# A change to a kernel

A Trainium2 kernel in Tile. Each change is traced through the code before it is run; then its result is given, and at the end why.

## The kernel

This version passes the check below. Parts that the changes do not touch are left out, as marked.

~~~python
import math
from contextlib import ExitStack
import concourse.bass as bass
import concourse.tile as tile
from concourse import mybir
from concourse.ap import dram_disjoint_views
from concourse.masks import make_identity
from concourse._compat import with_exitstack
F32 = mybir.dt.float32
I32 = mybir.dt.int32
AF = mybir.ActivationFunctionType
ALU = mybir.AluOpType
AX = mybir.AxisListType
ROUND = 12582912.0
TWO_PI = 6.283185
EPS = 1e-5
@with_exitstack
def kernel_body(
    ctx: ExitStack,
    tc: tile.TileContext,
    x: bass.AP,
    proj: bass.AP,
    Wq: bass.AP,
    bq: bass.AP,
    Wk: bass.AP,
    bk: bass.AP,
    Wv: bass.AP,
    bv: bass.AP,
    Wo: bass.AP,
    bo: bass.AP,
    W1: bass.AP,
    b1: bass.AP,
    W2: bass.AP,
    b2: bass.AP,
    Wr: bass.AP,
    br: bass.AP,
    out: bass.AP,
):
    nc = tc.nc
    B, L, D = x.shape
    P = 128
    DH, M = proj.shape
    H = D // DH
    NC = L // P
    E, _, FF = W1.shape
    NF = FF // P
    NJ = 32 // DH
    NG = P // 32
    NS = NC + NJ
    class InOrder:
        def __init__(self, engine):
            self.engine = engine
        def __getattr__(self, op):
            def call(*args, **kwargs):
                ins = getattr(self.engine, op)(*args, **kwargs)
                tc.keep_in_program_order(ins)
                return ins
            return call
    pe, act, dve, pool = (InOrder(e) for e in (nc.tensor, nc.scalar, nc.vector, nc.gpsimd))
    const = ctx.enter_context(tc.tile_pool(name="const", bufs=1))
    io = ctx.enter_context(tc.tile_pool(name="io", bufs=2))
    seq = ctx.enter_context(tc.tile_pool(name="seq", bufs=1))
    small = ctx.enter_context(tc.tile_pool(name="small", bufs=2))
    feat = ctx.enter_context(tc.tile_pool(name="feat", bufs=2))
    wpool = ctx.enter_context(tc.tile_pool(name="wpool", bufs=4))
    keep = ctx.enter_context(tc.tile_pool(name="keep", bufs=5))
    slots = ctx.enter_context(tc.tile_pool(name="slots", bufs=3))
    groups = ctx.enter_context(tc.tile_pool(name="groups", bufs=2))
    ps_p = ctx.enter_context(tc.tile_pool(name="ps_p", bufs=1, space=bass.MemoryType.PSUM))
    ps_a = ctx.enter_context(tc.tile_pool(name="ps_a", bufs=1, space=bass.MemoryType.PSUM))
    ps_f = ctx.enter_context(tc.tile_pool(name="ps_f", bufs=3, space=bass.MemoryType.PSUM))
    def mm(*args, **kwargs):
        pe.matmul(*args, **kwargs)
    def tr(*args):
        pe.transpose(*args)
    def abank(name):
        return ps_a.tile([P, 512], F32, tag="a", name=name)
    def fbank(name):
        return ps_f.tile([P, 512], F32, tag="f", name=name)
    def act_copy(dst, src):
        act.activation(dst, src, AF.Identity)
    xs = {}
    def load_x(b):
        t = io.tile([P, NC, D], F32, tag="x", name=f"x_{b}", bufs=3)
        nc.sync.dma_start(out=t, in_=x[b].rearrange("(p c) d -> p c d", c=NC))
        xs[b] = t
    load_x(0)
    wnat = const.tile([P, 4, D], F32, name="wnat")
    for i, w in enumerate((Wq, Wk, Wv, Wo)):
        nc.scalar.dma_start(out=wnat[:, i, :], in_=w)
    ident = const.tile([P, P], F32, name="ident")
    make_identity(nc, ident)
    def column(value, name):
        t = const.tile([P, 1], F32, name=name)
        nc.gpsimd.memset(t, value)
        return t
    magic = column(ROUND, "magic")
    halfpi = column(math.pi / 2, "halfpi")
    eps = column(EPS, "eps")
    mhalf = column(-0.5, "mhalf")
    onehalf = column(1.5, "onehalf")
    mone = column(-1.0, "mone")
    one = column(1.0, "one")
    euler = column(math.e, "euler")
    low = column(-3e38, "low")
    def small_wide(t):
        return t.to_broadcast([P, NC])
    mask = const.tile([P, NJ], F32, name="mask")
    nc.vector.tensor_reduce(
        mask, ident.rearrange("p (g j d) -> p j g d", j=NJ, d=DH), AX.XY, ALU.add
    )
    prep = const.tile([P, M], F32, name="prep")
    for h in range(H):
        nc.sync.dma_start(out=prep[DH * h : DH * (h + 1), :], in_=proj)
    pbd = const.tile([P, NJ * M], F32, name="pbd")
    nc.vector.tensor_tensor(
# ... lines 117 to 121 left out
    cmask = const.tile([P, NJ, D], F32, name="cmask")
# ... lines 123 to 127 left out
    NB = E * NF
    brow = const.tile([NB + 2, P], F32, name="brow")
# ... lines 130 to 132 left out
    b1s = const.tile([E, FF], F32, name="b1s")
    nc.scalar.dma_start(out=b1s, in_=b1)
    bvb = const.tile([P, D], F32, name="bvb")
    nc.gpsimd.dma_start(out=bvb, in_=bv.partition_broadcast(P))
    bob = const.tile([P, D], F32, name="bob")
    nc.gpsimd.dma_start(out=bob, in_=bo.partition_broadcast(P))
    brb = const.tile([P, E], F32, name="brb")
    nc.gpsimd.dma_start(out=brb, in_=br.partition_broadcast(P))
    wr = const.tile([P, E], F32, name="wr")
    nc.gpsimd.dma_start(out=wr, in_=Wr)
    b2s = const.tile([E, D], F32, name="b2s")
    nc.gpsimd.dma_start(out=b2s, in_=b2)
    desc = const.tile([P, NC, E], F32, name="desc")
# ... lines 146 to 156 left out
    gstart = [sum(GROUPS[:i]) for i in range(len(GROUPS))]
    NT = [NC * 2 * n + E - 1 for n in GROUPS]
    zero = const.tile([P, 4 * D], F32, name="zero")
    nc.gpsimd.memset(zero, 0.0)
    ys_d, os_d = [], []
# ... lines 162 to 164 left out
    def clear(i):
        for t0 in range(0, NT[i], 4):
            k = min(4, NT[i] - t0)
            nc.sync.dma_start(
                out=ys_d[i][t0 * P : (t0 + k) * P, :].rearrange("(p k) d -> p (k d)", k=k),
                in_=zero[:, 0 : k * D],
            )
    ones = const.tile([P, P], F32, name="ones")
    nc.gpsimd.memset(ones, 1.0)
    ltri = const.tile([P, P], F32, name="ltri")
# ... lines 175 to 177 left out
    upto = const.tile([P, E, E], F32, name="upto")
# ... lines 179 to 181 left out
    ramp_i = const.tile([P, max(NT)], I32, name="ramp_i")
    nc.gpsimd.iota(ramp_i, pattern=[[1, max(NT)]], base=0, channel_multiplier=0)
    ramp = const.tile([P, max(NT)], F32, name="ramp")
    nc.gpsimd.tensor_copy(ramp, ramp_i)
    own_i = const.tile([P, 1], I32, name="own_i")
    nc.gpsimd.iota(own_i, pattern=[[0, 1]], base=0, channel_multiplier=1)
    own = const.tile([P, 1], F32, name="own")
# ... lines 189 to 192 left out
    wT = const.tile([P, 4, D], F32, name="wT")
# ... lines 194 to 196 left out
    bcol = const.tile([P, NB + 2], F32, name="bcol")
    dve.tensor_copy(bcol, bps[:, 0 : NB + 2])
    scale = 1.0 / (2.0 * math.pi * math.sqrt(DH))
    bqk = const.tile([P, 2], F32, name="bqk")
    dve.tensor_scalar(bqk, bcol[:, NB : NB + 2], scale, None, ALU.mult)
    bdiag = const.tile([P, NF, E * E], F32, name="bdiag")
# ... lines 203 to 206 left out
    nb1s = const.tile([E, FF], F32, name="nb1s")
    nc.vector.tensor_scalar(nb1s, b1s, -1.0, None, ALU.mult)
    tasks = {}
    now = 0
    def at(step, slot, fn):
        assert (step, SLOTS.index(slot)) >= (now, 0), (step, slot)
        tasks.setdefault((step, slot), []).append(fn)
    def run(slot):
        for fn in tasks.pop((now, slot), ()):
            fn()
    def stage(index, name):
        t = wpool.tile([P, FF + NF * D], F32, tag="w", name=name)
        nc.sync.dma_start(out=t, in_=wcat[index].rearrange("o p n -> (o p) n"))
        return t
    shift = const.tile([E, D], F32, name="shift")
    def shifts():
        sps = fbank("sps")
        for e in range(E):
            wst = stage(slice(e, e + 1), f"wsh_{e}")
            for c in range(NF):
                mm(
                    sps[0:E, 0:D],
                    bdiag[:, c, ts(e, E)],
                    wst[:, FF + D * c : FF + D * (c + 1)],
                    start=(e == 0 and c == 0),
                    stop=(e == E - 1 and c == NF - 1),
                )
            yield
        dve.tensor_tensor(shift, sps[0:E, 0:D], b2s, ALU.add)
        yield
    def front_act(p, name):
        r = feat.tile([P, NG * 512], F32, tag="r", name="r" + name)
        act.activation(r, p.rearrange("p g n -> p (g n)"), AF.Identity, bias=magic, scale=1.0)
        return r
    def front_dve(p, r):
        dve.scalar_tensor_tensor(
            r, r, ROUND, p.rearrange("p g n -> p (g n)"), ALU.subtract, ALU.subtract
        )
    def absolute(r, name):
        f = feat.tile([P, 2, NG * 512], F32, tag="f", name="f" + name)
        dve.tensor_scalar(
            f[:, 1, :].bitcast(I32), r.bitcast(I32), 0x7FFFFFFF, None, ALU.bitwise_and
        )
        return f
    def stats(z, mv, chunks):
        st = small.tile([P, NC, 6], F32, tag="st", name="st", bufs=4)
        for c in chunks:
            dve.bn_stats(st[:, c, :], z[:, c, :])
            dve.bn_aggr(mv[:, c, :], st[:, c, :])
    def inverse(mv, eng):
        ve = small.tile([P, NC], F32, tag="ve", name="ve")
        pool.tensor_tensor(ve, mv[:, :, 1], small_wide(eps), ALU.add)
        rs = small.tile([P, NC], F32, tag="rs", name="rs")
        pool.tensor_tensor(rs, ve, small_wide(mhalf), ALU.pow)
        nw = small.tile([P, NC], F32, tag="nw", name="nw")
        eng.tensor_tensor(nw, rs, rs, ALU.mult)
        eng.tensor_tensor(nw, nw, ve, ALU.mult)
        eng.tensor_scalar(nw, nw, mhalf, onehalf, ALU.mult, ALU.add)
        eng.tensor_tensor(rs, rs, nw, ALU.mult)
        nb = small.tile([P, NC], F32, tag="nb", name="nb")
        eng.tensor_tensor(nb, mv[:, :, 0], rs, ALU.mult)
        eng.tensor_tensor(nb, nb, small_wide(mone), ALU.mult)
        return rs, nb
    def normalize(dst, z, rs, nb, eng):
        for c in range(NC):
            eng.tensor_scalar(
                dst[:, c, :], z[:, c, :], rs[:, c : c + 1], nb[:, c : c + 1], ALU.mult, ALU.add
            )
    class Sequence:
        def __init__(self, b):
            self.b = b
            self.g = group_of(b)
        def p_xT(self):
            b = self.b
            self.xt = xs.pop(b)
            if 0 < b < B - 2:
                load_x(b + 2)
            self.ps = fbank(f"xT_ps_{b}")
            for c in range(NC):
                tr(self.ps[:, ts(c)], self.xt[:, c, :], ident)
        def v_xT(self):
            self.xT = seq.tile([P, L], F32, tag="xT", name=f"xT_{self.b}")
            act_copy(self.xT, self.ps)
            self.xb = seq.tile([P, NC, D], F32, tag="xb", name=f"xb_{self.b}", bufs=2)
            pool.tensor_tensor(
                self.xb, self.xt, bob.unsqueeze(1).to_broadcast([P, NC, D]), ALU.add
            )
        def p_qk(self, i):
            self.ps = fbank(f"{'qk'[i]}ps_{self.b}")
            mm(self.ps, wT[:, i, :], self.xT, start=True, stop=True)
        def v_qk(self, i):
            t = seq.tile(
                [P, L], F32, tag="qk"[i] + "T", name=f"{'qk'[i]}T_{self.b}", bufs=2 - i
            )
            if i:
                dve.tensor_scalar(
                    t, self.ps, bcol[:, NB + i : NB + i + 1], scale, ALU.add, ALU.mult
                )
                self.kT = t
            else:
                act.activation(t, self.ps, AF.Identity, bias=bqk[:, 0:1], scale=scale)
                self.qT = t
        def p_v(self):
            self.ps = fbank(f"vps_{self.b}")
            for c in range(NC):
                mm(self.ps[:, ts(c)], self.xT[:, ts(c)], wT[:, 2, :], start=True, stop=True)
        def v_v(self):
            v = seq.tile([P, NC, D], F32, tag="v", name=f"v_{self.b}")
            dve.tensor_tensor(
                v,
                self.ps.rearrange("p (c d) -> p c d", d=D),
                bvb.unsqueeze(1).to_broadcast([P, NC, D]),
                ALU.add,
            )
            self.vm = seq.tile([P, NC, NJ, D], F32, tag="vm", name=f"vm_{self.b}")
# ... lines 322 to 328 left out
        def prepare(self, s0):
            at(s0, "b2", self.p_xT)
            at(s0, "e3", self.v_xT)
            at(s0 + 1, "b2", lambda: self.p_qk(0))
            at(s0 + 1, "e3", lambda: self.v_qk(0))
            at(s0 + 2, "b2", lambda: self.p_qk(1))
            at(s0 + 2, "e3", lambda: self.v_qk(1))
            at(s0 + 2, "b3", self.p_v)
            at(s0 + 3, "e1", self.v_v)
        def prepare_now(self):
            self.p_xT()
            self.v_xT()
            for i in range(2):
                self.p_qk(i)
                self.v_qk(i)
            self.p_v()
            self.v_v()
        def phases(self, i):
            p = ps_p.tile([P, NG, 512], F32, tag="p", name=f"p{'kq'[i >= NC]}_{self.b}_{i}")
            for g in range(NG):
                r0 = 32 * g
                if i < NC:
                    lhs, rhs = self.kT[r0 : r0 + 32, ts(i)], pbd[r0 : r0 + 32, :]
                else:
                    lhs, rhs = pbd[r0 : r0 + 32, ts(i - NC)], self.qT[r0 : r0 + 32, :]
                mm(p[:, g, :], lhs, rhs, start=True, stop=True)
            return p
# ... lines 356 to 383 left out
        def v_kvT(self):
            self.kvs = seq.tile([P, 2 * M], F32, tag="kvs", name=f"kvs_{self.b}")
            dve.tensor_scalar(self.kvs, self.kvT[:, 0 : 2 * M], 1.0 / M, None, ALU.mult)
        def p_kv(self):
            self.kps = fbank(f"kvps_{self.b}")
            for cs in range(2):
                tr(self.kps[:, ts(cs)], self.kvs[:, ts(cs)], ident)
        def v_kv(self):
            self.kv = seq.tile([P, 2, NJ, D], F32, tag="kv", name=f"kv_{self.b}")
            dve.tensor_tensor(
                self.kv,
                self.kps[:, 0 : 2 * M]
                .rearrange("p (s d) -> p s d", s=2)
                .unsqueeze(2)
                .to_broadcast([P, 2, NJ, D]),
                cmask.unsqueeze(1).to_broadcast([P, 2, NJ, D]),
                ALU.mult,
            )
        def v_aT(self):
            self.aT = seq.tile([P, L], F32, tag="aT", name=f"aT_{self.b}")
            act_copy(self.aT, self.oT)
        def p_z(self):
            self.zps = fbank(f"zps_{self.b}")
            for c in range(NC):
                mm(self.zps[:, ts(c)], self.aT[:, ts(c)], wT[:, 3, :], start=True, stop=True)
        def v_z(self):
            self.z = seq.tile([P, NC, D], F32, tag="z", name=f"z_{self.b}")
            dve.tensor_tensor(
                self.z, self.zps.rearrange("p (c d) -> p c d", d=D), self.xb, ALU.add
            )
            self.mv = small.tile([P, NC, 2], F32, tag="mv", name=f"mv_{self.b}")
            stats(self.z, self.mv, range(NC))
        def v_y(self):
            rs, nb = inverse(self.mv, self.side)
            self.y = keep.tile([P, NC, D], F32, tag="y", name=f"y_{self.b}", bufs=3)
            normalize(self.y, self.z, rs, nb, self.side)
        def p_yT(self):
            self.yps = fbank(f"yT_ps_{self.b}")
            for c in range(NC):
                tr(self.yps[:, ts(c)], self.y[:, c, :], ident)
        def v_yT(self):
            self.yT = seq.tile([P, L], F32, tag="yT", name=f"yT_{self.b}")
            act_copy(self.yT, self.yps)
        def p_route(self):
            self.lps = fbank(f"lps_{self.b}")
            for c in range(NC):
                mm(
                    self.lps[:, E * c : E * (c + 1)], self.yT[:, ts(c)], wr,
                    start=True, stop=True,
                )
        def v_route(self):
            shape = [P, NC, E]
            lg = small.tile(shape, F32, tag="lg", name=f"lg_{self.b}")
            dve.tensor_tensor(
                lg,
                self.lps[:, 0 : NC * E].rearrange("p (c e) -> p c e", e=E),
                brb.unsqueeze(1).to_broadcast(shape),
                ALU.add,
            )
            self.lg = lg
            self.m1, oh1 = self.first_max(lg, 1)
            self.oh = (oh1,)
        def first_max(self, src, n):
            shape = [P, NC, E]
            def wide(a):
                return a.unsqueeze(2).to_broadcast(shape)
            m = small.tile([P, NC], F32, tag=f"m{n}", name=f"m{n}_{self.b}")
            dve.tensor_reduce(m, src, AX.X, ALU.max)
            q = small.tile(shape, F32, tag=f"q{n}", name=f"q{n}_{self.b}")
            dve.tensor_tensor(q, src, wide(m), ALU.is_equal)
            dve.tensor_tensor(q, q, desc, ALU.mult)
            qm = small.tile([P, NC], F32, tag=f"qm{n}", name=f"qm{n}_{self.b}")
            dve.tensor_reduce(qm, q, AX.X, ALU.max)
            oh = keep.tile(shape, F32, tag=f"oh{n}", name=f"oh{n}_{self.b}")
            dve.tensor_tensor(oh, q, wide(qm), ALU.is_equal)
            return m, oh
        def v_second(self):
            b, eng = self.b, self.side
            shape = [P, NC, E]
            def wide(a):
                return a.unsqueeze(2).to_broadcast(shape)
            def stile(tag):
                return small.tile(shape, F32, tag=tag, name=f"{tag}_{b}")
            def col(tag):
                return small.tile([P, NC], F32, tag=tag, name=f"{tag}_{b}")
            (oh1,), m1 = self.oh, self.m1
            l2 = stile("l2")
            dve.scalar_tensor_tensor(l2, oh1, -3e38, self.lg, ALU.mult, ALU.add)
            m2, oh2 = self.first_max(l2, 2)
            self.oh = (oh1, oh2)
            self.chosen = small.tile(shape, F32, tag="chosen", name=f"chosen_{b}")
            eng.tensor_tensor(self.chosen, oh1, oh2, ALU.add)
            self.before = small.tile([P, NC + 1, E], F32, tag="before", name=f"before_{b}")
            if self.g.members:
                eng.tensor_copy(self.before[:, 0, :], self.g.members[-1].before[:, NC, :])
            else:
                eng.memset(self.before[:, 0, :], 0.0)
            for c in range(NC):
                eng.tensor_tensor(
                    self.before[:, c + 1, :], self.before[:, c, :], self.chosen[:, c, :], ALU.add
                )
            self.g.members.append(self)
            self.w = keep.tile([P, 2, NC], F32, tag="w", name=f"w_{b}")
            d = col("d")
            pool.tensor_tensor(d, m2, m1, ALU.subtract)
            pool.tensor_tensor(d, small_wide(euler), d, ALU.pow)
            s = col("sum")
            pool.tensor_tensor(s, d, small_wide(one), ALU.add)
            dve.reciprocal(self.w[:, 0, :], s)
            pool.tensor_tensor(self.w[:, 1, :], d, self.w[:, 0, :], ALU.mult)
            self.ww = stile("ww")
            pool.tensor_tensor(self.ww, oh1, wide(self.w[:, 0, :]), ALU.mult)
            ow = stile("ow")
            pool.tensor_tensor(ow, oh2, wide(self.w[:, 1, :]), ALU.mult)
            pool.tensor_tensor(self.ww, self.ww, ow, ALU.add)
        def p_rank(self):
            n = NC * E
            self.rps = fbank(f"rps_{self.b}")
            mm(
                self.rps[:, 0:n], ltri, self.chosen.rearrange("p c e -> p (c e)"),
                start=True, stop=False,
            )
            mm(
                self.rps[:, 0:n], ones, self.before[:, 0:NC, :].rearrange("p c e -> p (c e)"),
                start=False, stop=True,
            )
            mm(self.rps[:, n : n + E], ones, self.before[:, NC, :], start=True, stop=True)
        def v_rank(self):
            n = NC * E
            self.rank = keep.tile([P, (NC + 1) * E], F32, tag="rank", name=f"rank_{self.b}")
            dve.tensor_copy(self.rank, self.rps[:, 0 : n + E])
            if len(self.g.members) == GROUPS[self.g.i]:
                self.g.places()
        def p_wT(self):
            self.tps = fbank(f"tps_{self.b}")
            for c in range(NC):
                tr(self.tps[0:E, ts(c)], self.ww[:, c, :], ident)
        def v_wT(self):
            self.wTt = seq.tile([E, L], F32, tag="wTt", name=f"wTt_{self.b}")
            act_copy(self.wTt, self.tps[0:E, :])
        def p_acc(self):
            self.cps = fbank(f"cps_{self.b}")
            for c in range(NC):
                mm(self.cps[:, ts(c)], self.wTt[:, ts(c)], shift, start=True, stop=True)
        def v_acc(self):
            self.acc = keep.tile([P, NC, D], F32, tag="acc", name=f"acc_{self.b}")
            dve.tensor_tensor(
                self.acc, self.cps.rearrange("p (c d) -> p c d", d=D), self.y, ALU.add
            )
        def finish(self, F):
            self.side = dve if self.b == B - 1 else pool
            at(F, "e3", self.v_aT)
            at(F, "b3", self.p_z)
            at(F + 1, "e1", self.v_z)
            at(F + 1, "e2", self.v_y)
            at(F + 2, "b1", self.p_yT)
            at(F + 2, "e2", self.v_yT)
            at(F + 2, "b2", self.p_route)
            at(F + 2, "e3", self.v_route)
            at(F + 3, "e1", self.v_second)
            at(F + 4, "b1", self.p_rank)
            at(F + 4, "e2", self.v_rank)
            at(F + 4, "b2", self.p_wT)
            at(F + 4, "e3", self.v_wT)
            at(F + 5, "b2", self.p_acc)
            at(F + 5, "e3", self.v_acc)
        def fetch(self):
            os = os_d[self.g.i]
            self.got = []
            for k in range(2):
                got = keep.tile([P, NC, D], F32, tag="got", name=f"got_{self.b}_{k}", bufs=4)
                for c in range(NC):
                    pool.indirect_dma_start(
                        got[:, c, :],
                        None,
                        os,
                        bass.IndirectOffsetOnAxis(ap=self.slot[:, k, c : c + 1], axis=0),
                    )
                self.got.append(got)
        def combine(self):
            for k in range(2):
                for c in range(NC):
                    dve.scalar_tensor_tensor(
                        self.acc[:, c, :], self.got[k][:, c, :], self.w[:, k, c : c + 1],
                        self.acc[:, c, :], ALU.mult, ALU.add,
                    )
        def v_out(self):
            self.mv = small.tile([P, NC, 2], F32, tag="mv", name=f"mvo_{self.b}")
            stats(self.acc, self.mv, range(NC))
        def store(self):
            rs, nb = inverse(self.mv, self.side)
            o = io.tile([P, NC, D], F32, tag="o", name=f"o_{self.b}")
            normalize(o, self.acc, rs, nb, self.side)
            nc.sync.dma_start(out=out[self.b].rearrange("(p c) d -> p c d", c=NC), in_=o)
    class Group:
        def __init__(self, i):
            self.i = i
            self.members = []
            self.dispatched = False
            self.next = 0
            self.hidden, self.maxed, self.answered = [], [], []
            self.yg, self.yps, self.yT, self.w = {}, {}, {}, {}
        def places(self):
            T = NT[self.i]
            n = NC * E
            def gtile(shape, tag, dtype=F32):
                return groups.tile(shape, dtype, tag=tag, name=f"{tag}_{self.i}")
            count = self.members[-1].rank[:, n : n + E]
            tiles = gtile([P, E], "tiles")
            dve.tensor_scalar(tiles, count, 1.0 / P, 0.49609375, ALU.mult, ALU.add)
            dve.tensor_scalar(tiles, tiles, ROUND, ROUND, ALU.add, ALU.subtract)
            run_ = gtile([P, E, E], "run")
            dve.tensor_tensor(run_, tiles.unsqueeze(1).to_broadcast([P, E, E]), upto, ALU.mult)
            end = gtile([P, E], "end")
            dve.tensor_reduce(end, run_, AX.X, ALU.add)
            first = gtile([P, E], "first")
            dve.tensor_tensor(first, end, tiles, ALU.subtract)
            dve.tensor_scalar(first, first, float(P), None, ALU.mult)
            views = dram_disjoint_views(ys_d[self.i], 2 * NC * len(self.members))
            for m in self.members:
                place = small.tile([P, NC, E], F32, tag="place", name=f"place_{m.b}")
                dve.tensor_tensor(
                    place,
                    m.rank[:, 0:n].rearrange("p (c e) -> p c e", e=E),
                    first.unsqueeze(1).to_broadcast([P, NC, E]),
                    ALU.add,
                )
                slot = small.tile([P, 2, NC], F32, tag="slot", name=f"slot_{m.b}")
                for k, oh in enumerate(m.oh):
                    mine = small.tile([P, NC, E], F32, tag="mine", name=f"mine_{m.b}_{k}")
                    dve.tensor_tensor(mine, place, oh, ALU.mult)
                    dve.tensor_reduce(slot[:, k, :], mine, AX.X, ALU.add)
                m.slot = keep.tile([P, 2, NC], I32, tag="slot_i", name=f"slot_i_{m.b}")
                dve.tensor_copy(m.slot, slot)
                for k in range(2):
                    for c in range(NC):
                        pool.indirect_dma_start(
                            views.pop(),
                            bass.IndirectOffsetOnAxis(ap=m.slot[:, k, c : c + 1], axis=0),
                            m.y[:, c, :],
                            None,
                        )
            over = gtile([P, T, E], "over")
            dve.tensor_tensor(
                over,
                end.unsqueeze(1).to_broadcast([P, T, E]),
                ramp[:, 0:T].unsqueeze(2).to_broadcast([P, T, E]),
                ALU.is_le,
            )
            expert = gtile([P, T], "expert")
            dve.tensor_reduce(expert, over, AX.X, ALU.add)
            dve.tensor_scalar(expert, expert, float(E - 1), None, ALU.min)
            self.expert = gtile([P, T], "expert_i", I32)
            dve.tensor_copy(self.expert, expert)
            self.sel = gtile([E, T], "sel")
            dve.tensor_scalar(self.sel, expert[0:E, :], own[0:E, :], None, ALU.is_equal)
            at(now, "b3", self.p_bias)
            at(now + 1, "e1", self.v_bias)
            self.dispatched = True
            feed()
            self.start = now + LAG if self.i + 1 < len(GROUPS) else math.inf
            waiting.append(self)
        def p_bias(self):
            T = NT[self.i]
            self.nps = fbank(f"nps_{self.i}")
            for c in range(NF):
                mm(self.nps[:, T * c : T * (c + 1)], nb1s[:, ts(c)], self.sel, start=True, stop=True)
        def v_bias(self):
            T = NT[self.i]
            self.nb1 = groups.tile([P, T, NF], F32, tag="nb1", name=f"nb1_{self.i}")
            dve.tensor_copy(
                self.nb1, self.nps[:, 0 : NF * T].rearrange("p (c t) -> p t c", t=T)
            )
        def weights(self, t):
            e = nc.values_load(
                self.expert[0:1, t : t + 1],
                engines=[mybir.EngineType.SP],
                min_val=0,
                max_val=E - 1,
                skip_runtime_bounds_check_because="a count of experts, at most E - 1 by the minimum",
            )
            self.w[t] = stage(bass.ds(e, 1), f"wst_{self.i}_{t}")
        def load(self, k):
            t0 = 4 * k
            n = min(4, NT[self.i] - t0)
            self.yg[k] = slots.tile([P, 4, D], F32, tag="yg", name=f"yg_{self.i}_{k}", bufs=2)
            nc.sync.dma_start(
                out=self.yg[k][:, 0:n, :],
                in_=ys_d[self.i][t0 * P : (t0 + n) * P, :].rearrange("(k p) d -> p k d", p=P),
            )
        def p_block(self, k):
            self.yps[k] = fbank(f"gps_{self.i}_{k}")
            for i in range(min(4, NT[self.i] - 4 * k)):
                tr(self.yps[k][:, ts(i)], self.yg[k][:, i, :], ident)
            del self.yg[k]
            used["load"] += 1
            feed()
        def v_blocks(self):
            for k, ps in list(self.yps.items()):
                n = P * min(4, NT[self.i] - 4 * k)
                self.yT[k] = slots.tile([P, 4 * P], F32, tag="yTg", name=f"yTg_{self.i}_{k}")
                dve.tensor_copy(self.yT[k][:, 0:n], ps[:, 0:n])
                del self.yps[k]
        def p_hidden(self, bank=None):
            t = self.next
            self.next += 1
            if bank is None:
                bank = fbank(f"hps_{self.i}_{t}")
            w = self.w.pop(t)
            for c in range(NF):
                mm(bank[:, ts(c)], w[:, ts(c)], self.yT[t // 4][:, ts(t % 4)], start=True, stop=True)
            used["weights"] += 1
            feed()
            self.hidden.append((t, w, bank))
        def v_maxes(self):
            for t, w, bank in self.hidden:
                hT = slots.tile([P, NF, P], F32, tag="hT", name=f"hT_{self.i}_{t}")
                dve.tensor_tensor(
                    hT,
                    bank.rearrange("p (c n) -> p c n", n=P),
                    self.nb1[:, t, :].unsqueeze(2).to_broadcast([P, NF, P]),
                    ALU.max,
                )
                self.maxed.append((t, w, bank, hT))
            self.hidden = []
        def p_answers(self):
            for t, w, bank, hT in self.maxed:
                for c in range(NF):
                    mm(
                        bank[:, 0:D],
                        hT[:, c, :],
                        w[:, FF + D * c : FF + D * (c + 1)],
                        start=(c == 0),
                        stop=(c == NF - 1),
                    )
                self.answered.append((t, bank))
            self.maxed = []
        def v_answers(self):
            for t, bank in self.answered:
                t0 = t - t % 4
                k = min(4, NT[self.i] - t0)
                if t == t0:
                    self.og = slots.tile([P, 4, D], F32, tag="og", name=f"og_{self.i}_{t}", bufs=2)
                act_copy(self.og[:, t - t0, :], bank[:, 0:D])
                if t == t0 + k - 1:
                    nc.sync.dma_start(
                        out=os_d[self.i][t0 * P : (t0 + k) * P, :].rearrange(
                            "(k p) d -> p k d", p=P
                        ),
                        in_=self.og[:, 0:k, :],
                    )
                if t == NT[self.i] - 1:
                    waiting.remove(self)
                    for i, m in enumerate(self.members):
                        at(now + 1 + 2 * i, "e1", m.fetch)
                        at(now + 3 + 2 * i, "e3", m.combine)
                        at(now + 4 + 2 * i, "e1", m.v_out)
                        at(now + 4 + 2 * i, "e3", m.store)
            self.answered = []
    all_groups = [Group(i) for i in range(len(GROUPS))]
    def group_of(b):
        return all_groups[max(i for i, s in enumerate(gstart) if s <= b)]
    loads = [(g, k) for g in all_groups for k in range((NT[g.i] + 3) // 4)]
    stages = [(g, t) for g in all_groups for t in range(NT[g.i])]
    used = {"load": 0, "weights": 0}
    begun = {"load": 0, "weights": 0}
    def feed():
        for kind, todo, ahead in (("load", loads, 2), ("weights", stages, 3)):
            while begun[kind] < min(len(todo), used[kind] + ahead):
                g, n = todo[begun[kind]]
                if not g.dispatched:
                    break
                getattr(g, kind)(n)
                begun[kind] += 1
    waiting = []
    credit = 0.0
    def experts_vector():
        for g in list(waiting):
            g.v_answers()
            g.v_maxes()
            g.v_blocks()
    def experts_tensor(slot):
        nonlocal credit
        for g in list(waiting):
            done = g.next == NT[g.i]
            if slot != "b2" and not done and now >= g.start and g.next // 4 in g.yT:
                if credit >= 1.0:
                    credit -= 1.0
                    g.p_hidden()
            g.p_answers()
            if not done:
                k = g.next // 4
                if now >= g.start - 1 and k not in g.yT and k not in g.yps:
                    g.p_block(k)
                elif g.next % 4 == 3 and k + 1 not in g.yT and k + 1 not in g.yps and k + 1 in g.yg:
                    g.p_block(k + 1)
                break
    def body(s, i):
        nonlocal prev, older
        p = s.phases(i) if s else None
        r = front_act(p, f"_{s.b}_{i}") if s else None
        experts_vector()
        run("e1")
        f1 = absolute(prev[2], f"_{prev[0].b}_{prev[1]}") if prev else None
        experts_tensor("b1")
        run("b1")
        experts_vector()
        run("e2")
        if older:
            older[0].products(older[1], 0, older[2])
        if prev:
            act.activation(f1[:, 0, :], prev[2], AF.Sin, scale=-TWO_PI)
        if s:
            front_dve(p, r)
        experts_tensor("b2")
        run("b2")
        if older:
            older[0].products(older[1], 1, older[2])
        experts_vector()
        run("e3")
        if prev:
            act.activation(f1[:, 1, :], f1[:, 1, :], AF.Sin, bias=halfpi, scale=-TWO_PI)
        experts_tensor("b3")
        run("b3")
        older = (prev[0], prev[1], f1) if prev else None
        prev = (s, i, r) if s else None
    prev = older = None
    ahead = shifts()
    seqs = [Sequence(b) for b in range(B)]
    seqs[0].prepare_now()
    for b, s in enumerate(seqs):
        s0 = NS * b
        if b + 1 < B:
            seqs[b + 1].prepare(s0 + NC)
        at(s0 + NC + 1, "e3", s.v_kvT)
        at(s0 + NC + 1, "b3", s.p_kv)
        at(s0 + NC + 2, "e1", s.v_kv)
        s.finish(s0 + NS + 1)
        for i in range(NS):
            now = s0 + i
            if b == 0 and i >= NC + 2:
                for _ in range(5):
                    next(ahead, None)
            if b == 1 and i < len(GROUPS):
                clear(i)
            credit = min(2.0, credit + RATE)
            body(s, i)
    now += 1
    while tasks or waiting:
        if not prev and not older and len(waiting) == 1 and waiting[0] is all_groups[-1]:
            break
        credit = 2.0
        body(None, 0)
        now += 1
    g = all_groups[-1]
    tail = ps_p.tile([P, NG, 512], F32, tag="p", name="tail")
    for t in range(NT[g.i]):
        if t % 4 == 0:
            g.p_block(t // 4)
            for slot in SLOTS:
                run(slot)
            now += 1
            g.v_blocks()
        g.p_hidden(tail[:, t % NG, :])
        g.p_answers()
        g.v_answers()
        g.v_maxes()
    g.p_answers()
    g.v_answers()
    while tasks:
        for slot in SLOTS:
            run(slot)
        now += 1
GROUPS = (2, 2, 2, 1, 1)
LAG = 3
RATE = 1.5
SLOTS = ("e1", "b1", "e2", "b2", "e3", "b3")
def ts(i, size=128):
    return slice(i * size, (i + 1) * size)
_INS = [
    "L0_attn_x", "L0_attn_proj_mat", "L0_attn_Wq", "L0_attn_bq", "L0_attn_Wk", "L0_attn_bk",
# ... lines 865 to 867 left out
_OUTS = [((8, 512, 128), "float32")]
def kernel(**inputs):
# ... lines 870 to 876 left out
    for name in _INS:
        a = _np.ascontiguousarray(inputs[name])
        arrays[f"in_{name}_dram"] = a
        args.append(nc.dram_tensor(f"in_{name}_dram", a.shape, _mybir.dt.from_np(a.dtype), kind="ExternalInput").ap())
    for i, (shape, dtype) in enumerate(_OUTS):
        dt = _mybir.dt.from_np(_np.dtype(dtype))
        args.append(nc.dram_tensor(f"out_{i}_dram", shape, dt, kind="ExternalOutput").ap())
    with _tile.TileContext(nc) as tc:
        kernel_body(tc, *args)
    r = _run(nc, [arrays], core_ids=[0])
    got = tuple(r.results[0][f"out_{i}_dram"] for i in range(len(_OUTS)))
    return got[0]
~~~

## The check

Each version is built for the chip and then run in the instruction-level simulator with its race detector on. The run must end, and the outputs must be finite and agree with the reference within bounds. A version can fail by a data race, a semaphore race, a deadlock, NaN or inf, wrong values, a read of memory that it has not written, or a refusal by the build. The simulator fills memory that was never written with NaN and refuses most reads of bytes that still belong to an earlier tile. Tile gives a tile its slot at its first write; tiles of one tag take their slots in the order in which the code first writes them, while other ready work may be reordered; a deadlock over slots is found when the kernel is built.

## Change 1, to the kernel above

~~~diff
--- before.py
+++ after.py
@@ -65,10 +65,13 @@
     wpool = ctx.enter_context(tc.tile_pool(name="wpool", bufs=4))
     keep = ctx.enter_context(tc.tile_pool(name="keep", bufs=5))
     slots = ctx.enter_context(tc.tile_pool(name="slots", bufs=3))
-    groups = ctx.enter_context(tc.tile_pool(name="groups", bufs=2))
-    ps_p = ctx.enter_context(tc.tile_pool(name="ps_p", bufs=1, space=bass.MemoryType.PSUM))
+    groups = ctx.enter_context(tc.tile_pool(name="groups", bufs=3))
     ps_a = ctx.enter_context(tc.tile_pool(name="ps_a", bufs=1, space=bass.MemoryType.PSUM))
     ps_f = ctx.enter_context(tc.tile_pool(name="ps_f", bufs=3, space=bass.MemoryType.PSUM))
+    phase_banks = ExitStack()
+    ps_p = phase_banks.enter_context(
+        tc.tile_pool(name="ps_p", bufs=1, space=bass.MemoryType.PSUM)
+    )
     def mm(*args, **kwargs):
         pe.matmul(*args, **kwargs)
     def tr(*args):
@@ -269,6 +272,12 @@
         return rs, nb
     def normalize(dst, z, rs, nb, eng):
         for c in range(NC):
+            if eng is dve and c % 2:
+                act.activation(
+                    dst[:, c, :], z[:, c, :], AF.Identity,
+                    bias=nb[:, c : c + 1], scale=rs[:, c : c + 1],
+                )
+                continue
             eng.tensor_scalar(
                 dst[:, c, :], z[:, c, :], rs[:, c : c + 1], nb[:, c : c + 1], ALU.mult, ALU.add
             )
@@ -276,6 +285,8 @@
         def __init__(self, b):
             self.b = b
             self.g = group_of(b)
+            self.c0 = NC * (b - gstart[self.g.i])
+            self.last = b + 1 - gstart[self.g.i] == GROUPS[self.g.i]
         def p_xT(self):
             b = self.b
             self.xt = xs.pop(b)
@@ -454,7 +465,7 @@
             dve.tensor_tensor(q, q, desc, ALU.mult)
             qm = small.tile([P, NC], F32, tag=f"qm{n}", name=f"qm{n}_{self.b}")
             dve.tensor_reduce(qm, q, AX.X, ALU.max)
-            oh = keep.tile(shape, F32, tag=f"oh{n}", name=f"oh{n}_{self.b}")
+            oh = self.g.rows("oh", 2)[:, n - 1, self.c0 : self.c0 + NC, :]
             dve.tensor_tensor(oh, q, wide(qm), ALU.is_equal)
             return m, oh
         def v_second(self):
@@ -489,7 +500,7 @@
             pool.tensor_tensor(d, small_wide(euler), d, ALU.pow)
             s = col("sum")
             pool.tensor_tensor(s, d, small_wide(one), ALU.add)
-            dve.reciprocal(self.w[:, 0, :], s)
+            pool.tensor_tensor(self.w[:, 0, :], s, small_wide(mone), ALU.pow)
             pool.tensor_tensor(self.w[:, 1, :], d, self.w[:, 0, :], ALU.mult)
             self.ww = stile("ww")
             pool.tensor_tensor(self.ww, oh1, wide(self.w[:, 0, :]), ALU.mult)
@@ -510,10 +521,12 @@
             mm(self.rps[:, n : n + E], ones, self.before[:, NC, :], start=True, stop=True)
         def v_rank(self):
             n = NC * E
-            self.rank = keep.tile([P, (NC + 1) * E], F32, tag="rank", name=f"rank_{self.b}")
-            dve.tensor_copy(self.rank, self.rps[:, 0 : n + E])
-            if len(self.g.members) == GROUPS[self.g.i]:
-                self.g.places()
+            dve.tensor_copy(
+                self.g.rows("rank", 1)[:, 0, self.c0 : self.c0 + NC, :],
+                self.rps[:, 0:n].rearrange("p (c e) -> p c e", e=E),
+            )
+            if self.last:
+                self.g.places(self.rps[:, n : n + E])
         def p_wT(self):
             self.tps = fbank(f"tps_{self.b}")
             for c in range(NC):
@@ -536,17 +549,30 @@
             at(F, "b3", self.p_z)
             at(F + 1, "e1", self.v_z)
             at(F + 1, "e2", self.v_y)
-            at(F + 2, "b1", self.p_yT)
-            at(F + 2, "e2", self.v_yT)
-            at(F + 2, "b2", self.p_route)
-            at(F + 2, "e3", self.v_route)
-            at(F + 3, "e1", self.v_second)
-            at(F + 4, "b1", self.p_rank)
-            at(F + 4, "e2", self.v_rank)
+            if self.b == B - 1:
+                at(F + 1, "b2", self.p_yT)
+                at(F + 1, "e3", self.v_yT)
+                at(F + 1, "b3", self.p_route)
+                at(F + 2, "e1", self.v_route)
+                at(F + 2, "e1", self.v_second)
+                at(F + 2, "b1", self.p_rank)
+                at(F + 2, "e2", self.v_rank)
+                at(F + 2, "b2", self.p_wT)
+                at(F + 2, "e3", self.v_wT)
+                at(F + 2, "b3", self.p_acc)
+                at(F + 3, "e1", self.v_acc)
+                return
+            at(F + 2, "b2", self.p_yT)
+            at(F + 2, "e3", self.v_yT)
+            at(F + 2, "b3", self.p_route)
+            at(F + 3, "e1", self.v_route)
+            at(F + 3, "e2", self.v_second)
+            at(F + 3, "b3", self.p_rank)
+            at(F + 4, "e1", self.v_rank)
             at(F + 4, "b2", self.p_wT)
             at(F + 4, "e3", self.v_wT)
-            at(F + 5, "b2", self.p_acc)
-            at(F + 5, "e3", self.v_acc)
+            at(F + 5, "b1", self.p_acc)
+            at(F + 5, "e2", self.v_acc)
         def fetch(self):
             os = os_d[self.g.i]
             self.got = []
@@ -557,7 +583,9 @@
                         got[:, c, :],
                         None,
                         os,
-                        bass.IndirectOffsetOnAxis(ap=self.slot[:, k, c : c + 1], axis=0),
+                        bass.IndirectOffsetOnAxis(
+                            ap=self.g.slot[:, k, self.c0 + c : self.c0 + c + 1], axis=0
+                        ),
                     )
                 self.got.append(got)
         def combine(self):
@@ -567,6 +595,32 @@
                         self.acc[:, c, :], self.got[k][:, c, :], self.w[:, k, c : c + 1],
                         self.acc[:, c, :], ALU.mult, ALU.add,
                     )
+        def end(self):
+            mv = small.tile([P, NC, 2], F32, tag="mv", name=f"mvo_{self.b}")
+            o = io.tile([P, NC, D], F32, tag="o", name=f"o_{self.b}")
+            got = [
+                keep.tile([P, NC, D], F32, tag="got", name=f"got_{self.b}_{k}", bufs=4)
+                for k in range(2)
+            ]
+            for c in range(NC):
+                n = self.c0 + c
+                for k in range(2):
+                    pool.indirect_dma_start(
+                        got[k][:, c, :],
+                        None,
+                        os_d[self.g.i],
+                        bass.IndirectOffsetOnAxis(ap=self.g.slot[:, k, n : n + 1], axis=0),
+                    )
+            for c in range(NC):
+                for k in range(2):
+                    dve.scalar_tensor_tensor(
+                        self.acc[:, c, :], got[k][:, c, :], self.w[:, k, c : c + 1],
+                        self.acc[:, c, :], ALU.mult, ALU.add,
+                    )
+                stats(self.acc, mv, [c])
+            rs, nb = inverse(mv, dve)
+            normalize(o, self.acc, rs, nb, dve)
+            nc.sync.dma_start(out=out[self.b].rearrange("(p c) d -> p c d", c=NC), in_=o)
         def v_out(self):
             self.mv = small.tile([P, NC, 2], F32, tag="mv", name=f"mvo_{self.b}")
             stats(self.acc, self.mv, range(NC))
@@ -579,66 +633,79 @@
         def __init__(self, i):
             self.i = i
             self.members = []
+            self.kept = {}
             self.dispatched = False
             self.next = 0
             self.hidden, self.maxed, self.answered = [], [], []
             self.yg, self.yps, self.yT, self.w = {}, {}, {}, {}
-        def places(self):
-            T = NT[self.i]
-            n = NC * E
-            def gtile(shape, tag, dtype=F32):
-                return groups.tile(shape, dtype, tag=tag, name=f"{tag}_{self.i}")
-            count = self.members[-1].rank[:, n : n + E]
-            tiles = gtile([P, E], "tiles")
+        def tile(self, shape, tag, dtype=F32):
+            return groups.tile(shape, dtype, tag=tag, name=f"{tag}_{self.i}")
+        def rows(self, tag, k):
+            if tag not in self.kept:
+                shape = [P, k, NC * max(GROUPS), E]
+                self.kept[tag] = groups.tile(shape, F32, tag=tag, name=f"{tag}_{self.i}")
+            return self.kept[tag]
+        def places(self, count):
+            C = NC * len(self.members)
+            tiles = self.tile([P, E], "tiles")
             dve.tensor_scalar(tiles, count, 1.0 / P, 0.49609375, ALU.mult, ALU.add)
             dve.tensor_scalar(tiles, tiles, ROUND, ROUND, ALU.add, ALU.subtract)
-            run_ = gtile([P, E, E], "run")
+            run_ = self.tile([P, E, E], "run")
             dve.tensor_tensor(run_, tiles.unsqueeze(1).to_broadcast([P, E, E]), upto, ALU.mult)
-            end = gtile([P, E], "end")
-            dve.tensor_reduce(end, run_, AX.X, ALU.add)
-            first = gtile([P, E], "first")
-            dve.tensor_tensor(first, end, tiles, ALU.subtract)
+            self.end = self.tile([P, E], "end")
+            dve.tensor_reduce(self.end, run_, AX.X, ALU.add)
+            first = self.tile([P, E], "first")
+            dve.tensor_tensor(first, self.end, tiles, ALU.subtract)
             dve.tensor_scalar(first, first, float(P), None, ALU.mult)
-            views = dram_disjoint_views(ys_d[self.i], 2 * NC * len(self.members))
+            place = self.tile([P, NC * max(GROUPS), E], "place")[:, 0:C, :]
+            dve.tensor_tensor(
+                place,
+                self.rows("rank", 1)[:, 0, 0:C, :],
+                first.unsqueeze(1).to_broadcast([P, C, E]),
+                ALU.add,
+            )
+            mine = self.tile([P, 2, NC * max(GROUPS), E], "mine")[:, :, 0:C, :]
+            dve.tensor_tensor(
+                mine,
+                place.unsqueeze(1).to_broadcast([P, 2, C, E]),
+                self.rows("oh", 2)[:, :, 0:C, :],
+                ALU.mult,
+            )
+            slot = self.tile([P, 2, NC * max(GROUPS)], "slot")[:, :, 0:C]
+            dve.tensor_reduce(slot, mine, AX.X, ALU.add)
+            self.slot = self.tile([P, 2, NC * max(GROUPS)], "slot_i", I32)
+            dve.tensor_copy(self.slot[:, :, 0:C], slot)
+            views = dram_disjoint_views(ys_d[self.i], 2 * C)
             for m in self.members:
-                place = small.tile([P, NC, E], F32, tag="place", name=f"place_{m.b}")
-                dve.tensor_tensor(
-                    place,
-                    m.rank[:, 0:n].rearrange("p (c e) -> p c e", e=E),
-                    first.unsqueeze(1).to_broadcast([P, NC, E]),
-                    ALU.add,
-                )
-                slot = small.tile([P, 2, NC], F32, tag="slot", name=f"slot_{m.b}")
-                for k, oh in enumerate(m.oh):
-                    mine = small.tile([P, NC, E], F32, tag="mine", name=f"mine_{m.b}_{k}")
-                    dve.tensor_tensor(mine, place, oh, ALU.mult)
-                    dve.tensor_reduce(slot[:, k, :], mine, AX.X, ALU.add)
-                m.slot = keep.tile([P, 2, NC], I32, tag="slot_i", name=f"slot_i_{m.b}")
-                dve.tensor_copy(m.slot, slot)
                 for k in range(2):
                     for c in range(NC):
+                        n = m.c0 + c
                         pool.indirect_dma_start(
                             views.pop(),
-                            bass.IndirectOffsetOnAxis(ap=m.slot[:, k, c : c + 1], axis=0),
+                            bass.IndirectOffsetOnAxis(ap=self.slot[:, k, n : n + 1], axis=0),
                             m.y[:, c, :],
                             None,
                         )
-            over = gtile([P, T, E], "over")
+            i = SLOTS.index("e3" if self.members[-1].b == B - 1 else "e2")
+            at(now, SLOTS[i], self.v_experts)
+            at(now, "b3", self.p_bias)
+            at(now + 1, "e1", self.v_bias)
+        def v_experts(self):
+            T = NT[self.i]
+            over = self.tile([P, T, E], "over")
             dve.tensor_tensor(
                 over,
-                end.unsqueeze(1).to_broadcast([P, T, E]),
+                self.end.unsqueeze(1).to_broadcast([P, T, E]),
                 ramp[:, 0:T].unsqueeze(2).to_broadcast([P, T, E]),
                 ALU.is_le,
             )
-            expert = gtile([P, T], "expert")
+            expert = self.tile([P, T], "expert")
             dve.tensor_reduce(expert, over, AX.X, ALU.add)
             dve.tensor_scalar(expert, expert, float(E - 1), None, ALU.min)
-            self.expert = gtile([P, T], "expert_i", I32)
+            self.expert = self.tile([P, T], "expert_i", I32)
             dve.tensor_copy(self.expert, expert)
-            self.sel = gtile([E, T], "sel")
+            self.sel = self.tile([E, T], "sel")
             dve.tensor_scalar(self.sel, expert[0:E, :], own[0:E, :], None, ALU.is_equal)
-            at(now, "b3", self.p_bias)
-            at(now + 1, "e1", self.v_bias)
             self.dispatched = True
             feed()
             self.start = now + LAG if self.i + 1 < len(GROUPS) else math.inf
@@ -734,6 +801,8 @@
                     )
                 if t == NT[self.i] - 1:
                     waiting.remove(self)
+                    if self.i + 1 == len(GROUPS):
+                        continue
                     for i, m in enumerate(self.members):
                         at(now + 1 + 2 * i, "e1", m.fetch)
                         at(now + 3 + 2 * i, "e3", m.combine)
@@ -836,7 +905,8 @@
         body(None, 0)
         now += 1
     g = all_groups[-1]
-    tail = ps_p.tile([P, NG, 512], F32, tag="p", name="tail")
+    phase_banks.close()
+    ps_t = ctx.enter_context(tc.tile_pool(name="ps_t", bufs=4, space=bass.MemoryType.PSUM))
     for t in range(NT[g.i]):
         if t % 4 == 0:
             g.p_block(t // 4)
@@ -844,7 +914,7 @@
                 run(slot)
             now += 1
             g.v_blocks()
-        g.p_hidden(tail[:, t % NG, :])
+        g.p_hidden(ps_t.tile([P, 512], F32, tag="t", name=f"tail_{t}"))
         g.p_answers()
         g.v_answers()
         g.v_maxes()
@@ -854,6 +924,8 @@
         for slot in SLOTS:
             run(slot)
         now += 1
+    for m in g.members:
+        m.end()
 GROUPS = (2, 2, 2, 1, 1)
 LAG = 3
 RATE = 1.5
~~~

### Trace

1. The diff in order.
- Pools: `groups` goes from 2 to 3 bufs. `ps_p` moves behind `ps_f`, under its own `phase_banks` stack.
- `normalize`: odd chunks go to ScalarE when `eng is dve`.
- `Sequence`: gains `c0` and `last`. The one-hots move from `keep` tiles to slices of a group tile `oh`.
- `v_second`: the reciprocal becomes a GpSimd `pow` with `mone`.
- `v_rank`: ranks go to a group tile, and the count is read from `rps`.
- `finish`: slots are moved, with a short schedule for the last sequence.
- `fetch` uses `self.g.slot`; a new `end` serves the last group.
- `places` is batched, and `v_experts` is split off.
- `v_answers` skips the last group's tasks. The tail uses pool `ps_t`, 4 bufs, after `phase_banks.close()`.

2. Shapes. L = 512 gives NC = 4. `kps` viewed as `(s d)` with s = 2 gives M = 128. A phase bank 512 wide gives NJ = 4, so NS = 8. GROUPS (2,2,2,1,1) starts at 0,2,4,6,7. E is not printed; 8 is used for counts, so NT would be 23,23,23,15,15.

3. PSUM space. `ps_a` 1 + `ps_f` 3 + `ps_p` 4 = 8 banks. After the close, `ps_t` takes 4 one-bank slots: 1+3+4 = 8. `ps_p` is the last PSUM pool printed, so the close is in stack order. Does a tail matmul run over phases still being read? Tile tracks the release of each tile over all its accessors, and the loop breaks only with `not prev and not older`, so all readers of `p` have been traced. Closed.

4. Tail liveness. For each t: `p_hidden` into tile t, `p_answers` for t-1, `v_answers` for t-1, `v_maxes` for t. Tile t lives until `v_answers` at t+1, so two are live out of 4. At t = 0 `maxed` is empty; at t = 14 the two trailing calls finish it. In a bank, `v_maxes` reads all 512 columns before `p_answers` overwrites `bank[:, 0:D]` with `start=(c == 0)`. The four hidden matmuls each start and stop on disjoint columns, so a cleared bit costs nothing.

5. `normalize` on ScalarE: `Identity` with `scale=rs[:, c:c+1]` and `bias=nb[:, c:c+1]`. The Trainium skill's ScalarE page gives func(scale*in + bias) with [128,1] pointer operands, the same z*rs+nb. `inverse` writes both first.

6. Group rows. For b = 1, c0 = 4, so the slice is 4:8 of 8 rows; for b = 6 and b = 7, c0 = 0. `places` has C = 8, 8, 8, 4, 4 and reads `0:C` only. Is every row written? `oh` index 0 comes from `v_route` and index 1 from `v_second`, for each member; `rank` comes from each member's `v_rank` before `places`. `last` is true for b = 1, 3, 5, 6, 7, and `members.append(self)` has run by then. The unused half for one-member groups is never read. `slot_i` is filled in `0:C`, and `fetch` reads c0+c below C.

7. Operand forms in `places`. `mine` is [P,2,C,E], with `place` broadcast on dim 1: three free dims, as `v_kv` uses [P,2,NJ,D]. Its reduction over X gives [P,2,C]. `count` is one PSUM input to VectorE at fp32, which is legal. `views` has 2*C entries and the loops pop 2*4*members, the same number.

8. GpSimd `pow`: s = 1 + e^(m2-m1) lies in (1, 2], so s^-1 is finite. All operands are SBUF tiles. The Trainium skill does not say how exact `pow` is; the weight enters linearly, and the preceding power of `euler` already uses the operation unrefined. A small error is the most to expect.

9. Schedule, ordinary b. F = 8b+9. `p_yT` b2, `v_yT` e3, `p_route` b3, then F+3: `v_route` e1, `v_second` e2, `p_rank` b3, then F+4: `v_rank` e1. Each read follows its write. `places` at e1 queues `v_experts` at e2 of the same step, which has not been popped; `p_bias` at b3 follows `sel`. For b = 7, F = 65: `v_route` and `v_second` share (67,e1) in append order; `p_rank` b1, `v_rank` e2, `v_experts` e3, `p_bias` b3, `v_bias` (68,e1). If the loop breaks at 68, the first tail pass runs that step's slots before `v_maxes`. Closed.

10. Do the moved `fbank` calls wedge the 3 banks? A bank with a later PE write is the danger: a hidden bank taken at b3 is answered at the next b1, after that b1's own hidden. At most two such banks exist, leaving one that rotates. Worst trip at b3: hidden, block, `kps`, `nps` at steps 5 mod 8. `nps` waits for the block bank; its reader `v_blocks` comes on VectorE in the next `experts_vector`, which needs `v_maxes` on the already issued hidden and no later matmul. At b1 of step 6 mod 8: older hidden, new hidden, block, `cps`. The older one is answered in that slot before the block, and ScalarE copies it at e2 behind `front_act`, whose phases were issued earlier. For ordinary b, `lps` and `rps` now sit in b3 of steps 3 and 4 mod 8, and are read by VectorE at the next e1. No cycle.

11. Slot cycles in `groups`, 3 bufs. Group 3's `slot_i` (step 61) needs group 0's fetches. Group 0 starts at 24 with about 1.5 tiles a step: done near 40, fetches by 44. Group 4 at 67 needs group 1's: done near 57, fetches by 60. `keep` tag `w`, 5 bufs: b = 7 writes at 67 and needs the combine of b = 2, near 60. `acc` of b = 7 at 68 needs the store of b = 2, near 61. `y`, 3 bufs: y_7 at 66 needs y_4, scattered at 53. These hold with margin for E near 8.

12. `end`. Group 4's tasks are skipped by `continue`, and `m.end()` runs after all tasks, so `acc` (68,e1) and the `os_d` stores are traced before the gathers. `got` needs 2 of 4 slots. Four `st` tiles fit 4 bufs, each writing and reading its own `c`. `mv[:, c, :]` is complete for all c before `inverse`. The name `end` is a method of `Sequence` and a tile of `Group`: no clash.

13. SBUF. `groups` grows by several KiB. Printed tiles sum to roughly 175 to 190 KiB against about 208 KiB usable, though omitted lines prevent an exact total.

14. Weighing. No step ended in a fault. The riskiest new access is the tail's reuse of the `ps_p` banks by `ps_t`; it is closed by Tile's release over all accessors and the `not prev and not older` break. Next is `slot_i` living until `fetch`, closed by `bufs=3` with the step counts in 11. The version is expected to pass. Residual doubt lies in omitted lines, the value of E and the closing of a pool midway.

Verdict before the run: it passes the check (chance of passing: 85 in 100).

### Result

The version passed the check. It also gave the right result on a Trainium2 chip.

## Why change 1 passed

A near version deadlocked:

~~~text
DeadlockException: Deadlock detected!
Tile yg_3_2_5561 (needed by I-5562, InstDMACopy from kernel.py::737) is waiting for a slot of tag 'yg' of pool 'slots' (bufs=2); all of that tag's slots are held by yg_3_0_5221, yg_3_1_5397.
Tile slot_i_4_5426 (needed by I-5427, InstTensorCopy from kernel.py::55) is waiting for a slot of tag 'slot_i' of pool 'groups' (bufs=2); all of that tag's slots are held by slot_i_2_4109, slot_i_3_4906.
Tile wst_3_0_5507 (needed by I-5508, InstDMACopy from kernel.py::222) is waiting for a slot of tag 'w' of pool 'wpool' (bufs=4); all of that tag's slots are held by wst_2_19_5280, wst_2_20_5328, wst_2_21_5387, wst_2_22_5481.
[cut]
~~~

From that version to this one:

~~~diff
--- before.py
+++ after.py
@@ -66,5 +66,5 @@
     keep = ctx.enter_context(tc.tile_pool(name="keep", bufs=5))
     slots = ctx.enter_context(tc.tile_pool(name="slots", bufs=3))
-    groups = ctx.enter_context(tc.tile_pool(name="groups", bufs=2))
+    groups = ctx.enter_context(tc.tile_pool(name="groups", bufs=3))
     ps_a = ctx.enter_context(tc.tile_pool(name="ps_a", bufs=1, space=bass.MemoryType.PSUM))
     ps_f = ctx.enter_context(tc.tile_pool(name="ps_f", bufs=3, space=bass.MemoryType.PSUM))
~~~

The easiest place to break is `slot_i`. It is now one tile per group, written by `dve.tensor_copy(self.slot[:, :, 0:C], slot)` in `places` and read until the last `fetch`, which is queued only after the group's last tile is answered. `groups` with `bufs=3` keeps it right: group 4's tile takes group 1's slot.

Group 4 reaches `places` at step 67. Group 1 starts at 40 and, at 1.5 tiles a step, answers its 23 tiles near 56, with its fetches a few steps later. Group 2 starts only at 56 and is unfinished at 67.

With `bufs=2`, the message shows `slot_i_4` waiting on `slot_i_2` and `slot_i_3`. `dve` keeps program order, so group 2's later `v_maxes` stand behind the blocked copy, while group 2's fetches need those tiles. The held `wst_2_19` to `wst_2_22` show group 2 unfinished; the `yg` and `wst` waits are likely consequences. The message is cut, so the full cycle is inferred.

The rule, slots taken in write order and freed after the last access, is Tile's; the message shows only the waiting tile and the holders. The earlier kernel kept `slot_i` per sequence in `keep`, `bufs=5`, so sequence 7 waited on sequence 2, in group 1.

The trace in hindsight. Step 11 decided it: it took `slot_i` as held until `fetch`, and placed group 3 on group 0's slot and group 4 on group 1's, which is the count that `bufs=3` provides. Step 14 ranked this second, behind the tail's reuse of the phase banks. The guess E = 8 in step 2 is supported by the message: `wst_2_22` precedes `wst_3_0`, so group 2 has 23 tiles, 16 + E - 1. Step 13's space total rested on left-out lines, step 8's accuracy of `pow` on an expectation. The pass settles space, `pow` within the check's bounds, and the pool closed midway; the chip run also gave the right result.

To carry over. When tiles kept per sequence become one tile per group, recount the slots: find which earlier group's last reader must finish before the new first write, and check that its remaining work does not stand behind that write on an engine kept in program order.
